# A change to a kernel

A Trainium2 kernel in raw Bass. Each change is traced through the code before it is run; then its result is given, and at the end why.

## The inputs

From the reference program:

~~~python
kernel_name = 'mk_prb_d1_jaxref_r4_e9536c'
_drawn_inputs = setup_inputs
def setup_inputs(seed: int=0):
    np.random.seed(seed)
    _w = jnp.asarray
    def _L0_attn_setup():
        import jax, jax.numpy as jnp
        import numpy as np
        D_MODEL = 256
        N_HEADS = 16
        D_HEAD = D_MODEL // N_HEADS
        B, T = (2, 512)
        EPS = 1e-05
        key = jax.random.key(seed)
        ks = jax.random.split(key, 5)
        s = 1.0 / np.sqrt(D_MODEL)
        return {'x': jax.random.normal(ks[0], (B, T, D_MODEL), dtype=jnp.float32), 'W_q': jax.random.normal(ks[1], (D_MODEL, D_MODEL), dtype=jnp.float32) * s, 'W_k': jax.random.normal(ks[2], (D_MODEL, D_MODEL), dtype=jnp.float32) * s, 'W_v': jax.random.normal(ks[3], (D_MODEL, D_MODEL), dtype=jnp.float32) * s, 'W_o': jax.random.normal(ks[4], (D_MODEL, D_MODEL), dtype=jnp.float32) * s, 'gn_weight': jnp.ones((D_MODEL,), dtype=jnp.float32), 'gn_bias': jnp.zeros((D_MODEL,), dtype=jnp.float32)}
    _L0_attn_in = _L0_attn_setup()
    def _L0_ffn_setup():
        import jax, jax.numpy as jnp
        import numpy as np
        D, H, O, E, TOPK = (256, 1024, 256, 8, 2)
        B, L = (2, 512)
        ROUTE_SCALE = 1.0
        key = jax.random.key(seed)
        ks = jax.random.split(key, 7)
        gb = float(np.sqrt(6.0 / (E + D)))
        return {'x': jax.random.normal(ks[0], (B, L, D), dtype=jnp.float32), 'gate_w': jax.random.uniform(ks[1], (E, D), jnp.float32, -gb, gb), 'gate_b': jnp.zeros((E,), jnp.float32), 'w1': jax.random.normal(ks[2], (E, D, H), jnp.float32) * 0.02, 'b1': jnp.zeros((E, H), jnp.float32), 'w2': jax.random.normal(ks[3], (E, H, O), jnp.float32) * 0.02, 'b2': jnp.zeros((E, O), jnp.float32)}
    _L0_ffn_in = _L0_ffn_setup()
    _d = {'L0_attn_x': _L0_attn_in['x'], 'L0_attn_W_q': _L0_attn_in['W_q'], 'L0_attn_W_k': _L0_attn_in['W_k'], 'L0_attn_W_v': _L0_attn_in['W_v'], 'L0_attn_W_o': _L0_attn_in['W_o'], 'L0_attn_gn_weight': _L0_attn_in['gn_weight'], 'L0_attn_gn_bias': _L0_attn_in['gn_bias'], 'L0_ffn_gate_w': _L0_ffn_in['gate_w'], 'L0_ffn_gate_b': _L0_ffn_in['gate_b'], 'L0_ffn_w1': _L0_ffn_in['w1'], 'L0_ffn_b1': _L0_ffn_in['b1'], 'L0_ffn_w2': _L0_ffn_in['w2'], 'L0_ffn_b2': _L0_ffn_in['b2']}
    _x0 = _d['L0_attn_x']
    _d['L0_attn_x'] = jax.random.normal(jax.random.fold_in(jax.random.key(seed), 1), (4, 1024, 256), dtype=_x0.dtype)
    del _x0
    return _d
def setup_inputs(seed=0):
    import zlib
    import numpy as np
    out = dict(_drawn_inputs(seed))
    spreads = {'L0_attn_gn_weight': (1.0, 0.2),
     'L0_attn_gn_bias': (0.0, 0.1),
     'L0_ffn_gate_b': (0.0, 0.721),
     'L0_ffn_b1': (0.0, 0.474),
     'L0_ffn_b2': (0.0, 0.1)}
    factors = {}
    for name, (base, spread) in spreads.items():
        noise = np.random.default_rng([zlib.crc32(name.encode()), seed]).standard_normal(out[name].shape)
        drawn = base * np.exp(spread * noise) if base else spread * noise
        out[name] = jnp.asarray(drawn.astype(out[name].dtype))
    for name, factor in factors.items():
        out[name] = (out[name] * factor).astype(out[name].dtype)
    return out
~~~

## The kernel

This version passes the check below. Parts that the changes do not touch are left out, as marked.

~~~python
from contextlib import ExitStack
import numpy as np
import concourse.bass as bass
from concourse import mybir
F32 = mybir.dt.float32
FR = mybir.dt.float32r
BF16 = mybir.dt.bfloat16
I32 = mybir.dt.int32
ALU = mybir.AluOpType
ACT = mybir.ActivationFunctionType
AX = mybir.AxisListType.X
P = 128
B, T, D = 4, 1024, 256
KC = D // P
NT = B * T // P
CB = T // P
H, DH = 16, 16
HP = P // DH
HB = 4
NB = H // HB
QH = 2
QR = QH * DH
E, F = 8, 1024
FC = F // P
SLOT = 256
SJ = SLOT // P
NS = (2 * NT * P - E) // SLOT + E
NK = NT * P // SLOT
EPS = 1e-5
GRP = 4
EC = P // GRP
COUNT_AT = 5
LATE = 12
YT = 2 * LATE - 4
H_BANK = (4, 5, 2, 3)
NG = NT // GRP
BIG = 1e30
TOKEN, SHARE, RANK = D, D + 1, D + 3
W = D + 4
PASSES = ((0, 0), (0, 1), (1, 0))
def constants():
    i = np.arange(P)
    gam = 1.0 - 2.0 ** (-5.0 - np.arange(H, dtype=np.float64))
    head = (np.arange(D) // DH)
    local = (i % P) // DH
    tab_q = gam[head][None, :] ** (i[:, None] - 64.0) / np.sqrt(DH)
    same = local[:, None] == local[None, :]
# ... lines 48 to 50 left out
    cols = {
# ... lines 52 to 58 left out
        "slot_rows": np.tile(np.arange(NK) * float(SLOT), (P, 1)),
        "slot_no": np.tile(np.arange(NS) * 1.0, (P, 1)),
# ... lines 61 to 63 left out
        "rank_low": np.tile(E - np.arange(E) * 1.0, (P, 1)),
# ... lines 65 to 69 left out
    return np.concatenate(list(cols.values()), 1).astype(np.float32), where
def run_steps(eng, first, last, lo, hi, step):
    for i in range(first, lo):
        step(i, i % 2)
    assert lo % 2 == 0 and hi % 2 == 0
    with eng.Fori(lo // 2, hi // 2) as pair:
        step(pair * 2, 0)
        step(pair * 2 + 1, 1)
    for i in range(hi, last):
        step(i, i % 2)
def within(n, count):
    return not isinstance(n, int) or 0 <= n < count
def wait(eng, sem, value):
    if isinstance(value, int) and value <= 0:
        return
    eng.wait_ge(sem, value)
def build(nc, where, x, wq_t, wkv_t, wo_t, gn, gate_t, gate_b, w1, w2, b1, b2, const, out):
    xs_rows = nc.dram_tensor("xs_rows", [NS * SLOT, W], F32).ap()
    sum_rows = nc.dram_tensor("sum_rows", [NT * P + SLOT, D], F32).ap()
# ... lines 89 to 92 left out
    with ExitStack() as ctx:
        def sb(name, shape, dt=F32):
            return ctx.enter_context(nc.sbuf_tensor(name, shape, dt))
        def sem(name):
            return ctx.enter_context(nc.semaphore(name))
        class Arena:
            def __init__(self, name, words, dt):
                self.t, self.words, self.at = sb(name, [P, words], dt), words, 0
# ... lines 101 to 111 left out
        C = {k: cst[:, a:b] for k, (a, b) in where.items()}
        ident = C["ident"]
        decay = C["decay"].rearrange("p (c i) -> p c i", c=KC)
        xn_rows = sb("xn_rows", [P, NT, W])
        xn = xn_rows[:, :, 0:D]
# ... lines 117 to 138 left out
        stats = sb("stats", [P, 2, GRP, 6])
        mean_var = sb("mean_var", [P, 2, GRP, 2])
        std = sb("std", [P, 2, GRP])
        rstd = sb("rstd", [P, 2, GRP])
        ln_shift = sb("ln_shift", [P, 2, GRP])
        rt = [ff(NT, E) for _ in range(6)]
        rs = sb("rs", [P, 7, NT])
        slot_expert = sb("slot_expert", [P, NS])
        slot_rank = sb("slot_rank", [P, NS])
        re = sb("re", [P, 6, E])
        rk = sb("rk", [P, E, NK])
        rse = ff(NS, E)
        head_end = ff.at
        ff.at = 0
        y_early = ff(YT, D)
        h_spare = sb("h_spare", [P, 2, 2 * SLOT])
        xt = fr(2, 2, KC * P)
        early = 2 * KC * F + 2 * SJ * W + 2 * (FC + D + SJ)
        assert ff.at <= early
        ff.at = max(early, head_end)
        s_f = ff(NB, HB * P)
        after_route = ff.at
        kq_f = ff(2, 2 * D)
        kq_t = ff(2, 2, KC * P)
        q_diag = ff(2, KC, QH * P)
        v_pad = ff(2, H * 2 * DH)
        state_f = ff(KC, P)
        state_t = ff(KC, P)
        def v_own(par, c=None):
            pairs = H // QH if c is None else HP // QH
            return bass.AP(v_pad.tensor, v_pad[:, par, (c or 0) * HP * 2 * DH:(c or 0) * HP * 2 * DH + 1].offset,
                           [list(v_pad.ap[0]), [QH * 2 * DH, pairs], [3 * DH, QH], [1, DH]])
# ... lines 171 to 196 left out
        y_mv = sb("y_mv", [P, B, KC, 2])
        gn_t = sb("gn_t", [P, 8, B, KC])
        gn_ab = sb("gn_ab", [P, 2, B, 2, KC])
        ps = ctx.enter_context(nc.psum_tensor("ps", [P, 8, 512], F32))
        def logits_psum(g):
            return ps[:, 6, 0:P] if g < NG - 1 else ps[:, 7, 256:256 + P]
        s = {}
        for name in (
            "consts_in ident_in gate_zero ones gn_in wq_in wkv_in wo_in small_in w_split_h w_split_l zeroed spare_rows_out "
            "x_in0 x_in1 x_in2 x_in3 x_in4 x_in5 x_in6 x_in7 "
            "ln_stats ln_var ln_std ln_rstd ln_shift ln_xn_v ln_xn_a ln_xn_p y_home ln_t_psum ln_t_sb ln_logit_psum ln_logit_t ln_back_psum ln_logit "
            "route dve_route route_exp route_mask route_psum route_read rows_done route_done tables_done "
            "xt_psum xt_h xt_l kv_psum q_psum k_f q_f v kt_psum qt_psum k_t q_t q_diag "
            "s_psum s_f y_psum across_done u_psum st_t st_f y_t y_stats "
            "fence scat0 scat1 r_zero "
            "gn_chain gn_avg_psum gn_var gn_std gn_ab yn_f yn_h yn_l o_psum sums_x sums_in0 sums_in1 sums_in2 sums_in3 sums_in4 sums_in5 sums_in6 sums_in7 "
            "xs_in0 xs_in1 bias_in0 bias_in1 w1_in0 w1_in1 w2_in0 w2_in1 w1_h w1_l w2_h w2_l xst_psum xst_h xst_l "
            "h_psum h_f h_h h_l ys_psum ys_sum ys_sb gate_part pair_slot pairs_out spare out_sb out_done"
        ).split():
            s[name] = sem(name)
        block = ctx.enter_context(nc.Block())
        @block.sync
        def _(sp):
            def ln_load(g):
                tiles = slice(g * GRP, (g + 1) * GRP)
                sp.dma_start(xn[:, tiles, :], x_tiles[:, tiles, :]).then_inc(s[f"x_in{g}"], 16)
            def weights_in(n):
                src, name = ((wkv_t, "wkv_in"), (wq_t, "wq_in"), (wo_t, "wo_in"))[n]
                sp.dma_start(w_raw[n].rearrange("p (k n) -> p k n", k=KC), src.rearrange("(k p) n -> p k n", p=P)).then_inc(s[name], 16)
# ... lines 226 to 231 left out
            ln_load(2)
            weights_in(1)
            sp.dma_start(cst[:, P:], const[:, P:]).then_inc(s["consts_in"], 16)
            for g in range(3, NG):
                ln_load(g)
            sp.dma_start(gate_bias[:], gate_b.rearrange("(a e) -> a e", a=1).to_broadcast([P, E])).then_inc(s["small_in"], 16)
            weights_in(2)
            sp.dma_start(gn_sb[:], gn).then_inc(s["gn_in"], 16)
            sp.wait_ge(s["spare"], 1)
            with sp.Fori(0, NS) as sl:
                sp.dma_start(xs_slots[bass.ds(sl, 1)].rearrange("a p d -> (a p) d"),
                             spare_rows[:].rearrange("p j d -> p (j d)")).then_inc(s["spare_rows_out"], 16)
            for q in range(B * KC):
                sp.wait_ge(s["xt_psum"], 2 * q + 4)
                part = slice(q * P // (B * KC), (q + 1) * P // (B * KC))
                sp.dma_start(sum_rows[0:NT * P].rearrange("(p t) d -> p (t d)", p=P)[part],
                             x.rearrange("b (q t) d -> (b q) (t d)", t=NT)[part]).then_inc(s["sums_x"], 16)
            sp.wait_ge(s["y_stats"], KC * YT)
            for par in range(2):
                sp.wait_ge(s[f"scat{par}"], 16 * YT)
            sp.dma_start(xn[:, 0:YT, :], y_early).then_inc(s["y_home"], 16)
            sp.wait_ge(s["y_home"], 16)
            def expert(sl):
                return bass.ds(sp.value_load(expert_of[0:1, bass.ds(sl, 1)], min_val=0, max_val=E - 1), 1)
            def w1_load(sl, par):
                e = expert(sl)
                wait(sp, s["w1_h"], sl - 1)
                wait(sp, s["w1_l"], sl - 1)
                sp.dma_start(w1_raw[par], w1[e].rearrange("a p n -> (a p) n")).then_inc(s[f"w1_in{par}"], 16)
            def w2_load(sl, par):
                e = expert(sl)
                wait(sp, s["w2_h"], sl - 1)
                wait(sp, s["w2_l"], sl - 1)
                sp.dma_start(w2_raw[par], w2[e].rearrange("a p n -> (a p) n")).then_inc(s[f"w2_in{par}"], 16)
            def weights_load(sl, par):
                w1_load(sl, par)
                w2_load(sl, par)
            def rows_load(sl, par):
                wait(sp, s["xst_psum"], sl - 1)
                wait(sp, s["pair_slot"], sl - 1)
                sp.dma_start(xs[:, par].rearrange("p j d -> p (j d)"),
                             xs_slots[bass.ds(sl, 1)].rearrange("a p d -> (a p) d")).then_inc(s[f"xs_in{par}"], 16)
            def bias_load(sl, par):
                e = expert(sl)
                wait(sp, s["ys_sb"], sl - 1)
                sp.dma_start(b1_slot[:, par], b1[e].rearrange("a p n -> (a p) n")).then_inc(s[f"bias_in{par}"], 16)
                sp.dma_start(b2_slot[:, par], b2[e].to_broadcast([P, D])).then_inc(s[f"bias_in{par}"], 16)
# ... lines 279 to 289 left out
            def slot_step(sl, par):
                if within(sl + 2, NS):
                    weights_load(sl + 2, par)
                    rows_load(sl + 2, par)
                if within(sl + 1, NS):
                    bias_load(sl + 1, 1 - par)
# ... lines 296 to 305 left out
        def _(pool):
# ... lines 307 to 309 left out
            def ln_norm(g, par):
                pool.wait_ge(s["ln_rstd"], g + 1)
                nc.gpsimd.tensor_scalar(xn[:, g * GRP + 3], xn[:, g * GRP + 3], mean_var[:, par, 3, 0:1], rstd[:, par, 3:4],
                                        ALU.subtract, ALU.mult).then_inc(s["ln_xn_p"], 1)
            def proj_weight_low(n):
                pool.wait_ge(s["w_split_h"], n + 1)
                flat = (wkv, wq, wo)[n][:].rearrange("p s k n -> p s (k n)")
                nc.gpsimd.tensor_tensor(flat[:, 1], w_raw[n], flat[:, 0].bitcast(F32), ALU.subtract).then_inc(s["w_split_l"], 1)
# ... lines 318 to 332 left out
            def pairs_scatter(n, par):
                wait(pool, s["fence"], n)
                wait(pool, s[f"scat{par}"], (n - par) * 16)
                nc.gpsimd.tensor_tensor(fence_out[:, 0:1], eps_col[:], eps_col[:], ALU.add).then_inc(s["fence"], 1)
                for k in range(2):
                    nc.gpsimd.indirect_dma_start(
                        xs_rows, bass.IndirectOffsetOnAxis(ap=rows2[:, n, k:k + 1], axis=0),
                        xn_rows[:, n, :], None).then_inc(s[f"scat{par}"], 16)
# ... lines 341 to 346 left out
            def rows_scatter(sl, par):
                pool.wait_ge(s["ys_sb"], sl + 1)
                pool.wait_ge(s["sums_x"], 16 * B * KC)
                wait(pool, s["fence"], NT + sl)
                nc.gpsimd.tensor_tensor(fence_out[:, 0:1], eps_col[:], eps_col[:], ALU.add).then_inc(s["fence"], 1)
                for j in range(SJ):
                    nc.gpsimd.indirect_dma_start(
                        sum_rows, bass.IndirectOffsetOnAxis(ap=pair_slot[:, par, j:j + 1], axis=0),
                        ys[:, j * D:(j + 1) * D], None, compute_op=ALU.add).then_inc(s["pairs_out"], 16)
            run_steps(pool, 0, NS, 2, NS - 1, rows_scatter)
        @block.scalar
        def _(act):
            def ln_std(g, par):
                act.wait_ge(s["ln_var"], g + 1)
                nc.scalar.activation(std[:, par], mean_var[:, par, :, 1], ACT.Sqrt, bias=eps_col[:, 0:1]).then_inc(s["ln_std"], 1)
            def ln_norm(g, par):
                act.wait_ge(s["ln_shift"], g + 1)
                nc.scalar.activation(xn[:, g * GRP + 2], xn[:, g * GRP + 2], ACT.Identity,
                                     scale=rstd[:, par, 2:3], bias=ln_shift[:, par, 2:3]).then_inc(s["ln_xn_a"], 1)
            def ln_copies(g, par):
                wait(act, s["ln_logit_psum"], g - 1)
                for k in range(KC):
                    act.wait_ge(s["ln_t_psum"], KC * g + k + 1)
                    nc.scalar.activation(x_grp_t[:, par, k], ps[:, 2 * par + k, :], ACT.Copy).then_inc(s["ln_t_sb"], 1)
            def ln_logit_copy(g, par):
                act.wait_ge(s["ln_logit_psum"], g + 1)
                wait(act, s["ln_back_psum"], g - 1)
                nc.scalar.activation(logit_t[:, par], logits_psum(g), ACT.Copy).then_inc(s["ln_logit_t"], 1)
            def ln_step(g, par):
                if within(g + 1, NG):
                    ln_std(g + 1, 1 - par)
                if within(g, NG):
                    ln_norm(g, par)
                if within(g - 1, NG):
                    ln_copies(g - 1, 1 - par)
                if within(g - 2, NG):
                    ln_logit_copy(g - 2, par)
            def proj_weight_high(n):
                dst, name = ((wkv, "wkv_in"), (wq, "wq_in"), (wo, "wo_in"))[n]
                act.wait_ge(s[name], 16)
                nc.scalar.activation(dst[:].rearrange("p s k n -> p s (k n)")[:, 0], w_raw[n], ACT.Copy).then_inc(s["w_split_h"], 1)
            def w_high(k, sl, par):
                raw, parts_ = ((w1_raw, w1_r), (w2_raw, w2_r))[k]
                act.wait_ge(s[f"w{k + 1}_in{par}"], (sl - par) * 8 + 16)
                wait(act, s["ys_psum"] if k else s["h_psum"], sl - 1 if k else FC // 2 * (sl - 1))
                nc.scalar.activation(parts_[par][:, 0], raw[par], ACT.Copy).then_inc(s[f"w{k + 1}_h"], 1)
            def xs_high(sl, par):
                act.wait_ge(s["xst_psum"], sl + 1)
                wait(act, s["h_psum"], FC // 2 * sl)
                nc.scalar.activation(xs_r[:, 0], ps[:, 4 if isinstance(sl, int) and sl == 0 else par, :], ACT.Copy).then_inc(s["xst_h"], 1)
            def tokens_high(n, par):
                act.wait_ge(s["xt_psum"], n + 1)
                wait(act, s["kv_psum"], n - 1)
                wait(act, s["q_psum"], n - 1)
                nc.scalar.activation(xt[:, par, 0], ps[:, 4, 0:D], ACT.Copy).then_inc(s["xt_h"], 1)
            def values(n, par):
                act.wait_ge(s["k_f"], n + 1)
                wait(act, s["u_psum"], n - 1)
                wait(act, s["y_psum"], n - 1)
                nc.scalar.activation(v_own(par), ps[:, 4, D:2 * D].rearrange("p (g o d) -> p g o d", o=QH, d=DH), ACT.Copy).then_inc(s["v"], 1)
            def keys_back(n, par):
                act.wait_ge(s["kt_psum"], n + 1)
                wait(act, s["s_psum"], NB * (n - 1))
                nc.scalar.activation(kq_t[:, par, 0], ps[:, 6, 0:D], ACT.Copy).then_inc(s["k_t"], 1)
            def queries_back(n, par):
                act.wait_ge(s["qt_psum"], n + 1)
                wait(act, s["across_done"], n - 1)
                nc.scalar.activation(kq_t[:, par, 1], ps[:, 5, D:2 * D], ACT.Copy).then_inc(s["q_t"], 1)
            def diagonal_queries(n, par):
                act.wait_ge(s["qt_psum"], n + 1)
                wait(act, s["s_psum"], NB * (n - 1))
                for o in range(QH):
                    nc.scalar.activation(q_diag[:, par, :, o * P:(o + 1) * P], ps[:, 5, D:2 * D].rearrange("p (c i) -> p c i", c=KC),
                                         ACT.Copy, scale=C["own_head"][:, o:o + 1]).then_inc(s["q_diag"], 1)
            def output_back(n, par, early):
                act.wait_ge(s["y_psum"], n + 1)
                if isinstance(n, int) and n == 0:
                    act.wait_ge(s["w_split_l"], 3)
                if not early:
                    act.wait_ge(s[f"scat{par}"], (n - par) * 16 + 32)
                home = y_early if early else xn
                nc.scalar.activation(home[:, bass.ds(n, 1), :].rearrange("p a d -> p (a d)"), ps[:, 7, 0:D], ACT.Copy).then_inc(s["y_t"], 1)
            def chunk(i, par, early=False):
                if within(i - 1, NT):
                    output_back(i - 1, 1 - par, early)
                if within(i, NT):
                    queries_back(i, par)
                if within(i + 1, NT):
                    values(i + 1, 1 - par)
                if within(i + 1, NT):
                    keys_back(i + 1, 1 - par)
                if within(i + 1, NT):
                    diagonal_queries(i + 1, 1 - par)
                if within(i + 2, NT):
                    tokens_high(i + 2, par)
# ... lines 442 to 452 left out
            keys_back(0, 0)
            diagonal_queries(0, 0)
            ln_logit_copy(NG - 1, 1)
            tokens_high(1, 1)
            proj_weight_high(2)
            for i in range(COUNT_AT):
                chunk(i, i % 2, early=True)
            act.wait_ge(s["route"], 2)
            nc.scalar.activation(rt[2], rt[1], ACT.Exp).then_inc(s["route_exp"], 1)
            nc.scalar.activation(rs[:, 6], rs[:, 5], ACT.Exp).then_inc(s["route_exp"], 1)
            run_steps(act, COUNT_AT, YT + 1, COUNT_AT + 1, YT, lambda i, par: chunk(i, par, early=True))
            chunk(YT + 1, (YT + 1) % 2)
            run_steps(act, YT + 2, NT, YT + 2, 28, chunk)
            xs_high(0, 0)
            chunk(NT, NT % 2)
            w_high(1, 0, 0)
            def hidden(sl, par, hp):
                m = sl * (FC // 2) + hp
                act.wait_ge(s["h_psum"], m + 1)
                wait(act, s["h_l"], m - 3)
                for o in range(2):
                    last = nc.scalar.activation(h_f[hp][:, o * SLOT:(o + 1) * SLOT], ps[:, H_BANK[hp], o * SLOT:(o + 1) * SLOT], ACT.Relu,
                                                bias=b1_slot[:, par, 2 * hp + o:2 * hp + o + 1])
                last.then_inc(s["h_f"], 1)
            def hidden_high(sl, hp):
                act.wait_ge(s["h_f"], sl * (FC // 2) + hp + 1)
                wait(act, s["ys_psum"], sl)
                nc.scalar.activation(h_r[:, 0, hp * 2 * SLOT:(hp + 1) * 2 * SLOT], h_f[hp], ACT.Copy).then_inc(s["h_h"], 1)
# ... lines 481 to 510 left out
            def norm_half(hb):
                for c in range(KC):
                    nc.scalar.activation(y_t[:, hb * 4:hb * 4 + 4, c], y_t[:, hb * 4:hb * 4 + 4, c], ACT.Identity,
                                         scale=scale[:, hb:hb + 1, c], bias=shift[:, hb:hb + 1, c]).then_inc(s["yn_f"], 1)
                act.wait_ge(s["yn_f"], hb * 2 + 2)
                wait(act, s["o_psum"], hb - 3)
                nc.scalar.activation(yn_r[hb % 4][:, 0].rearrange("p c (t i) -> p t c i", t=4), y_t[:, hb * 4:hb * 4 + 4],
                                     ACT.Copy).then_inc(s["yn_h"], 1)
# ... lines 519 to 521 left out
        def _(pe):
            pe.wait_ge(s["ident_in"], 16)
            def parts(out_ap, lhs, rhs, start, stop, **kw):
                for n, (a, b) in enumerate(PASSES):
                    last = pe.matmul(out_ap, lhs(a), rhs(b), start=start and n == 0, stop=stop and n == 2, **kw)
                return last
            def ln_transposes(g, par):
                for name in ("ln_xn_v", "ln_xn_a", "ln_xn_p"):
                    pe.wait_ge(s[name], g + 1)
                wait(pe, s["ln_t_sb"], KC * (g - 1))
                for k in range(KC):
                    for t in range(GRP):
                        last = pe.transpose(ps[:, 2 * par + k, t * P:(t + 1) * P], xn[:, g * GRP + t, k * P:(k + 1) * P], ident)
                    last.then_inc(s["ln_t_psum"], 1)
            def ln_logits(g, par):
                if g == 0:
                    pe.wait_ge(s["small_in"], 16)
                pe.wait_ge(s["ln_t_sb"], KC * (g + 1))
                wait(pe, s["ln_logit_t"], g)
                for k in range(KC):
                    for t in range(GRP):
                        last = pe.matmul(logits_psum(g)[t * EC:(t + 1) * EC], gate_w[:, k, :], x_grp_t[:, par, k, t * P:(t + 1) * P],
                                         start=(k == 0), stop=(k == KC - 1), skip_group_check=True)
                last.then_inc(s["ln_logit_psum"], 1)
            def ln_back(g, par):
                pe.wait_ge(s["ln_logit_t"], g + 1)
                pe.matmul(ps[:, 7, g * GRP * E:(g + 1) * GRP * E], logit_t[:, par], ident.rearrange("p (t e) -> p t e", t=GRP)[:, :, 0:E],
                          start=True, stop=True, skip_group_check=True).then_inc(s["ln_back_psum"], 1)
            def x_transposes(n, par):
                wait(pe, s["v"], n)
                for k in range(KC):
                    last = pe.transpose(ps[:, 4, k * P:(k + 1) * P], xn[:, n, k * P:(k + 1) * P], ident)
                last.then_inc(s["xt_psum"], 1)
            def key_value_projection(n, par):
                pe.wait_ge(s["xt_l"], n + 1)
                for m, (a, b) in enumerate(PASSES):
                    for k in range(KC):
                        last = pe.matmul(ps[:, 4, :], xt[:, par, a, k * P:(k + 1) * P], wkv[:, b, k, :],
                                         start=(m == 0 and k == 0), stop=(m == 2 and k == KC - 1))
                last.then_inc(s["kv_psum"], 1)
            def query_projection(n, par):
                wait(pe, s["q_t"], n)
                for m, (a, b) in enumerate(PASSES):
                    for k in range(KC):
                        last = pe.matmul(ps[:, 5, 0:D], xt[:, par, a, k * P:(k + 1) * P], wq[:, b, k, :],
                                         start=(m == 0 and k == 0), stop=(m == 2 and k == KC - 1))
                last.then_inc(s["q_psum"], 1)
            def slot_transposes(sl, par):
                pe.wait_ge(s[f"xs_in{par}"], (sl - par) * 8 + 16)
                wait(pe, s["xst_h"], sl - 1)
                wait(pe, s["xst_l"], sl - 1)
                bank = 4 if isinstance(sl, int) and sl == 0 else par
                for k in range(KC):
                    for j in range(SJ):
                        last = pe.transpose(ps[:, bank, (k * SJ + j) * P:(k * SJ + j + 1) * P], xs[:, par, j, k * P:(k + 1) * P], ident)
                last.then_inc(s["xst_psum"], 1)
            def layer1(sl, par, pairs=range(FC // 2)):
# ... lines 579 to 582 left out
                for hp in pairs:
                    wait(pe, s["h_f"], (sl - 1) * (FC // 2) + hp + 1 if not isinstance(sl, int) or sl else 0)
                    for o in range(2):
                        for m, (a, b) in enumerate(PASSES):
# ... lines 587 to 592 left out
            def key_transposes(n, par):
                pe.wait_ge(s["k_f"], n + 1)
                for c in range(KC):
                    last = pe.transpose(ps[:, 6, c * P:(c + 1) * P], kq_f[:, par, c * P:(c + 1) * P], ident)
                last.then_inc(s["kt_psum"], 1)
            def query_transposes(n, par):
                pe.wait_ge(s["q_f"], n + 1)
                for c in range(KC):
                    last = pe.transpose(ps[:, 5, (KC + c) * P:(KC + c + 1) * P], kq_f[:, par, (KC + c) * P:(KC + c + 1) * P], ident)
                last.then_inc(s["qt_psum"], 1)
            def scores(n, par):
                if isinstance(n, int) and n == 0:
                    pe.wait_ge(s["k_t"], 1)
                pe.wait_ge(s["q_diag"], QH * (n + 1))
                for c in range(KC):
                    for g in range(NB):
                        rows = slice(g * QR, (g + 1) * QR)
                        if c == 0 and g == NB - 1 and n == COUNT_AT + 1:
                            pe.wait_ge(s["route_read"], 1)
                        last = pe.matmul(ps[:, g, c * QH * P:(c + 1) * QH * P], kq_t[rows, par, 0, c * P:(c + 1) * P],
                                         q_diag[rows, par, c], start=True, stop=True)
                        if c == KC - 1:
                            last.then_inc(s["s_psum"], 1)
            def across(n, par):
                pe.wait_ge(s["st_f"], n + 1)
                pe.wait_ge(s["q_t"], n + 1)
                if n == 0:
                    pe.wait_ge(s["ln_logit"], 1)
                for c in range(KC):
                    last = pe.matmul(ps[:, 7, c * P:(c + 1) * P], state_f[:, c], kq_t[:, par, 1, c * P:(c + 1) * P],
                                     start=(c == 0), stop=False, skip_group_check=True)
                last.then_inc(s["across_done"], 1)
            def inside(n, par):
                pe.wait_ge(s["s_f"], NB * (n + 1))
                for c in range(KC):
                    for o in range(QH):
                        for g in range(NB):
                            h = c * HP + g * QH + o
                            last = pe.matmul(ps[g * QR:(g + 1) * QR, 7, c * P:(c + 1) * P], v_pad[:, par, h * 2 * DH:(h + 1) * 2 * DH],
                                             s_f[:, g, (c * QH + o) * P:(c * QH + o + 1) * P], start=False,
                                             stop=(c == KC - 1 and o == QH - 1), skip_group_check=True)
                last.then_inc(s["y_psum"], 1)
            def state_sums(n, par):
                if isinstance(n, int) and n >= NT - 2:
                    pe.wait_ge(s["v"], n + 1)
                pe.wait_ge(s["k_t"], min(n + 2, NT) if isinstance(n, int) else n + 2)
                for c in range(KC):
                    last = pe.matmul(ps[:, 6, 256 + c * P:256 + (c + 1) * P], kq_f[:, par, c * P:(c + 1) * P], v_own(par, c),
                                     start=(c == 0), stop=(c == KC - 1), skip_group_check=True)
                last.then_inc(s["u_psum"], 1)
            def chunk(i, par):
                if within(i + 1, NT):
                    query_projection(i + 1, 1 - par)
                if within(i + 1, NT):
                    key_transposes(i + 1, 1 - par)
                if within(i, NT):
                    across(i, par)
                if within(i + 2, NT):
                    x_transposes(i + 2, par)
                if within(i + 1, NT):
                    query_transposes(i + 1, 1 - par)
                if within(i, NT - 1):
                    state_sums(i, par)
                if isinstance(i, int) and i == COUNT_AT:
                    token_counts(i)
                if isinstance(i, int) and i == NT - 1:
                    layer1(0, 0, (0, 1))
                if within(i, NT):
                    inside(i, par)
                if within(i + 1, NT):
                    scores(i + 1, 1 - par)
                if isinstance(i, int) and i == NT - 2:
                    pe.wait_ge(s["v"], NT)
                    slot_transposes(0, 0)
                if within(i + 2, NT):
                    key_value_projection(i + 2, par)
            def token_counts(i):
                pe.wait_ge(s["s_f"], NB * (i + 1))
                pe.wait_ge(s["route_mask"], 1)
                pe.wait_ge(s["tables_done"], 3)
                for k in range(2):
                    last = pe.matmul(ps[:, NB - 1, k * NT * E:(k + 1) * NT * E], token_sets[:, k], mask_bf[:],
                                     start=(k == 0), stop=(k == 1), skip_group_check=True)
                last.then_inc(s["route_psum"], 1)
# ... lines 677 to 685 left out
                    pe.wait_ge(s["w_split_h"], 2)
                    pe.wait_ge(s["w_split_l"], 2)
                    key_value_projection(0, 0)
                    query_projection(0, 0)
            ln_back(NG - 2, 0)
            key_transposes(0, 0)
            query_transposes(0, 0)
            x_transposes(1, 1)
            ln_logits(NG - 1, 1)
            scores(0, 0)
            key_value_projection(1, 1)
            ln_back(NG - 1, 1)
            for i in range(NT):
                chunk(i, i % 2)
            def layer2(sl, par):
                pe.wait_ge(s["w2_h"], sl + 1)
                pe.wait_ge(s["w2_l"], sl + 1)
                wait(pe, s["ys_sb"], sl - 1)
                for hc in range(FC):
                    if hc % 2 == 0:
                        pe.wait_ge(s["h_l"], sl * (FC // 2) + hc // 2 + 1)
                    for j in range(SJ):
                        at = hc * SLOT + j * P
                        last = parts(ps[:, 6 + par, j * D:(j + 1) * D], lambda a: h_r[:, a, at:at + P],
                                     lambda b: w2_r[par][:, b, hc * D:(hc + 1) * D], hc == 0 and j == 0, hc == FC - 1, skip_group_check=True)
                last.then_inc(s["ys_psum"], 1)
            def slot_step(sl, par):
                layer1(sl, par)
                if within(sl + 1, NS):
                    slot_transposes(sl + 1, 1 - par)
                layer2(sl, par)
            pe.wait_ge(s["s_f"], NT * NB)
            layer1(0, 0, (2, 3))
            slot_transposes(1, 1)
# ... lines 720 to 742 left out
        def _(dve):
            nc.vector.memset(eps_col[:], EPS).then_inc(s["tables_done"], 1)
            nc.vector.memset(token_sets[:, 0], 1.0).then_inc(s["tables_done"], 1)
            def ln_stats(g, par):
                dve.wait_ge(s[f"x_in{g}"], 16)
                for t in range(GRP):
                    nc.vector.bn_stats(stats[:, par, t], xn[:, g * GRP + t]).then_inc(s["ln_stats"], 1)
                dve.wait_ge(s["ln_stats"], GRP * (g + 1))
                wait(dve, s["ln_xn_p"], g - 1)
                for t in range(GRP):
                    last = nc.vector.bn_aggr(mean_var[:, par, t], stats[:, par, t])
                last.then_inc(s["ln_var"], 1)
            def ln_norm(g, par):
                dve.wait_ge(s["ln_std"], g + 1)
                wait(dve, s["ln_xn_p"], g - 1)
                wait(dve, s["ln_xn_a"], g - 1)
                nc.vector.reciprocal(rstd[:, par], std[:, par]).then_inc(s["ln_rstd"], 1)
                dve.wait_ge(s["ln_rstd"], g + 1)
                nc.vector.scalar_tensor_tensor(ln_shift[:, par], mean_var[:, par, :, 0], -1.0, rstd[:, par], ALU.mult, ALU.mult).then_inc(s["ln_shift"], 1)
                for t in range(2):
                    last = nc.vector.tensor_scalar(xn[:, g * GRP + t], xn[:, g * GRP + t], mean_var[:, par, t, 0:1], rstd[:, par, t:t + 1],
                                                   ALU.subtract, ALU.mult)
                last.then_inc(s["ln_xn_v"], 1)
            def ln_step(g, par):
                if within(g + 1, NG):
                    ln_stats(g + 1, 1 - par)
                if within(g, NG):
                    ln_norm(g, par)
            count = [0]
            def chained(ins):
                count[0] += 1
                ins.then_inc(s["dve_route"], 1)
                dve.wait_ge(s["dve_route"], count[0])
            def over_e(a):
                return a.unsqueeze(2).to_broadcast([P, NT, E])
            def over_t(a):
                return a.unsqueeze(1).to_broadcast([P, NT, E])
            V = nc.vector
# ... lines 781 to 785 left out
            def tables():
                dve.wait_ge(s["consts_in"], 16)
                V.tensor_tensor(token_sets[:, 1], C["causal"], ident, ALU.subtract).then_inc(s["tables_done"], 1)
                V.memset(state_f, 0.0).then_inc(s["st_f"], 1)
                V.memset(before[:, 0:1], 0.0)
                V.memset(ones_e, 1.0)
                V.tensor_copy(xn_rows[:, :, TOKEN], C["token_no"]).then_inc(s["tables_done"], 1)
            def all_logits():
                dve.wait_ge(s["small_in"], 32)
                dve.wait_ge(s["ln_back_psum"], NG)
                V.tensor_tensor(logits[:], ps[:, 7, 0:NT * E].rearrange("p (t e) -> p t e", t=NT),
                                gate_bias[:].unsqueeze(1).to_broadcast([P, NT, E]), ALU.add).then_inc(s["ln_logit"], 1)
            def shifted_logits():
                dve.wait_ge(s["ln_logit"], 1)
                chained(V.tensor_reduce(peak, logits[:], AX, ALU.max))
                V.tensor_tensor(shifted, logits[:], over_e(peak), ALU.subtract).then_inc(s["route"], 1)
                dve.wait_ge(s["route"], 1)
                chained(V.scalar_tensor_tensor(tmp, shifted, 0.0, over_t(C["rank_low"]), ALU.is_equal, ALU.mult))
            def first_expert():
                chained(V.tensor_reduce(first_rank, tmp, AX, ALU.max))
                chained(V.tensor_tensor(first, tmp, over_e(first_rank), ALU.is_equal))
                chained(V.scalar_tensor_tensor(rest, first, -BIG, logits[:], ALU.mult, ALU.add))
            def next_peaks():
                chained(V.tensor_reduce(next_peak, rest, AX, ALU.max))
                V.tensor_tensor(gap, next_peak, peak, ALU.subtract).then_inc(s["route"], 1)
                chained(V.tensor_tensor(tmp, rest, over_e(next_peak), ALU.is_equal))
                chained(V.tensor_tensor(tmp, tmp, over_t(C["rank_low"]), ALU.mult))
            def second_expert():
                chained(V.tensor_reduce(one, tmp, AX, ALU.max))
                chained(V.tensor_tensor(second, tmp, over_e(one), ALU.is_equal))
                V.tensor_tensor(mask_bf[:], first.rearrange("p t e -> p (t e)"), second.rearrange("p t e -> p (t e)"), ALU.add).then_inc(s["route_mask"], 1)
            def read_counts():
                dve.wait_ge(s["route_psum"], 1)
                V.tensor_copy(by_expert, ps[:, NB - 1, 0:NT * E].rearrange("p (t e) -> p e t", t=NT)).then_inc(s["dve_route"], 1)
                count[0] += 1
                V.tensor_copy(counts_after, ps[:, NB - 1, NT * E:2 * NT * E].rearrange("p (t e) -> p t e", t=NT)).then_inc(s["route_read"], 1)
            def gate_values():
                dve.wait_ge(s["route_exp"], 2)
                chained(V.tensor_reduce(one, probs, AX, ALU.add))
                chained(V.reciprocal(xn_rows[:, :, SHARE], one))
                chained(V.tensor_tensor(xn_rows[:, :, SHARE + 1], next_share, xn_rows[:, :, SHARE], ALU.mult))
            def tokens_upto():
                dve.wait_ge(s["dve_route"], count[0])
                dve.wait_ge(s["ones"], 1)
                chained(V.tensor_tensor_scan(upto.rearrange("p e t -> p (e t)"), ones_te,
                                             by_expert.rearrange("p e t -> p (e t)"), 0.0, ALU.mult, ALU.add))
# ... lines 832 to 841 left out
            def rows_of_tokens():
                chained(V.tensor_tensor(upto, upto, by_expert, ALU.subtract))
                chained(V.tensor_tensor(upto, upto, base.unsqueeze(2).to_broadcast([P, E, NT]), ALU.add))
                chained(V.tensor_tensor(rest, counts_after, upto.rearrange("p e t -> p t e"), ALU.add))
            def rows_of_pairs(k):
                chained(V.tensor_tensor(tmp, rest, (first, second)[k], ALU.mult))
                chained(V.tensor_reduce(rs[:, 4], tmp, AX, ALU.add))
                V.tensor_copy(rows2[:, :, k], rs[:, 4]).then_inc(s["rows_done"], 1)
                dve.wait_ge(s["rows_done"], k + 1)
            def experts_of_slots():
                chained(V.tensor_tensor(rse, C["slot_no"].unsqueeze(2).to_broadcast([P, NS, E]),
                                        slot_end.unsqueeze(1).to_broadcast([P, NS, E]), ALU.is_ge))
                chained(V.tensor_reduce(slot_expert[:], rse, AX, ALU.add))
                chained(V.tensor_scalar(slot_expert[:], slot_expert[:], float(E - 1), None, ALU.min))
                chained(V.tensor_scalar(slot_rank[:], slot_expert[:], -1.0, float(E), ALU.mult, ALU.add))
                V.tensor_copy(expert_of[:], slot_expert[:]).then_inc(s["route_done"], 1)
# ... lines 858 to 879 left out
            def tokens_low(m, par):
                dve.wait_ge(s["xt_h"], m + 1)
                wait(dve, s["kv_psum"], m - 1)
                wait(dve, s["q_psum"], m - 1)
                V.tensor_tensor(xt[:, par, 1], ps[:, 4, 0:256], xt[:, par, 0].bitcast(F32), ALU.subtract).then_inc(s["xt_l"], 1)
            def keys(m, par):
                dve.wait_ge(s["kv_psum"], m + 1)
                wait(dve, s["u_psum"], m - 1)
                wait(dve, s["kt_psum"], m - 1)
                V.tensor_tensor(kq_f[:, par, 0:D], ps[:, 4, 0:D], C["tab_k"], ALU.mult).then_inc(s["k_f"], 1)
            def queries(m, par):
                dve.wait_ge(s["q_psum"], m + 1)
                wait(dve, s["qt_psum"], m - 1)
                V.tensor_tensor(kq_f[:, par, D:2 * D], ps[:, 5, 0:D], C["tab_q"], ALU.mult).then_inc(s["q_f"], 1)
            def masked_scores(i, g):
                dve.wait_ge(s["s_psum"], NB * i + g + 1)
                wait(dve, s["y_psum"], i)
                V.tensor_tensor(s_f[:, g].rearrange("p (h i) -> p h i", h=HB), ps[:, g, :].rearrange("p (h i) -> p h i", h=HB),
                                C["causal"].unsqueeze(1).to_broadcast([P, HB, P]), ALU.mult).then_inc(s["s_f"], 1)
            def state_sum(m):
                dve.wait_ge(s["u_psum"], m + 1)
                dve.wait_ge(s["st_f"], m + 1)
                V.tensor_tensor(state_t, ps[:, 6, 256:512].rearrange("p (c i) -> p c i", c=KC), state_f, ALU.add).then_inc(s["st_t"], 1)
            def new_state(m):
                dve.wait_ge(s["st_t"], m + 1)
                dve.wait_ge(s["across_done"], m + 1)
                V.scalar_tensor_tensor(state_f, state_t, C["keep"][:, bass.ds(m + 1, 1)], decay, ALU.mult, ALU.mult).then_inc(s["st_f"], 1)
            def xs_low(sl, par):
                dve.wait_ge(s["xst_h"], sl + 1)
                wait(dve, s["h_psum"], FC // 2 * sl)
                V.tensor_tensor(xs_r[:, 1], ps[:, 4 if isinstance(sl, int) and sl == 0 else par, :], xs_r[:, 0].bitcast(F32), ALU.subtract).then_inc(s["xst_l"], 1)
            def output_stats(m, early=False):
                dve.wait_ge(s["y_t"], m + 1)
                for c in range(KC):
                    V.bn_stats(y_stats[:, c, bass.ds(m, 1)].rearrange("p a k -> p (a k)"),
                               (y_early if early else xn)[:, bass.ds(m, 1), c * P:(c + 1) * P].rearrange("p a i -> p (a i)")).then_inc(s["y_stats"], 1)
            def chunk(i, par, stats=1, route=False):
                if stats > 0 and within(i - 2, NT):
                    output_stats(i - 2, early=stats > 1)
                if within(i - 1, NT - 1):
                    state_sum(i - 1)
                if within(i + 1, NT):
                    tokens_low(i + 1, 1 - par)
                if within(i - 1, NT - 1):
                    new_state(i - 1)
                if route:
                    routing(i)
                if stats > 1:
                    output_stats(i - LATE, early=True)
                if within(i, NT):
                    masked_scores(i, 0)
                if within(i, NT):
                    masked_scores(i, 1)
                if route and i == 0:
                    all_logits()
                if isinstance(i, int) and i == NT - 1:
                    xs_low(0, 0)
                if within(i + 1, NT):
                    keys(i + 1, 1 - par)
                if within(i, NT):
                    masked_scores(i, 2)
                if within(i + 1, NT):
                    queries(i + 1, 1 - par)
                if within(i, NT):
                    masked_scores(i, 3)
                if route and i == COUNT_AT:
                    read_counts()
            for g in range(-1, NG):
                ln_step(g, g % 2)
                if g == 2:
                    tables()
                if g == 4:
                    tokens_low(0, 0)
                if g == 6:
                    keys(0, 0)
                    queries(0, 0)
            for i in range(LATE):
                chunk(i, i % 2, stats=0, route=True)
            run_steps(dve, LATE, 2 * LATE - 2, LATE, 2 * LATE - 2, lambda i, par: chunk(i, par, stats=2))
            run_steps(dve, 2 * LATE - 2, NT, 2 * LATE - 2, 28, chunk)
            def ys_gated(sl, par):
                dve.wait_ge(s["ys_psum"], sl + 1)
                dve.wait_ge(s[f"bias_in{par}"], (sl - par) * 16 + 32)
                wait(dve, s["pairs_out"], 32 * sl)
                V.tensor_tensor(ys.rearrange("p (j d) -> p j d", j=SJ), ps[:, 6 + par, :].rearrange("p (j d) -> p j d", j=SJ),
                                b2_slot[:, par].unsqueeze(1).to_broadcast([P, SJ, D]), ALU.add).then_inc(s["ys_sum"], 1)
                dve.wait_ge(s["ys_sum"], sl + 1)
                dve.wait_ge(s["pair_slot"], sl + 1)
                for j in range(SJ):
                    last = V.tensor_scalar(ys[:, j * D:(j + 1) * D], ys[:, j * D:(j + 1) * D], gate_slot[:, par, j:j + 1], None, ALU.mult)
                last.then_inc(s["ys_sb"], 1)
            def pair_copy(sl, par):
# ... lines 972 to 979 left out
            def w1_low(sl, par):
                dve.wait_ge(s["w1_h"], sl + 1)
                V.tensor_tensor(w1_r[par][:, 1], w1_raw[par], w1_r[par][:, 0].bitcast(F32), ALU.subtract).then_inc(s["w1_l"], 1)
            def w2_low(sl, par):
                dve.wait_ge(s["w2_h"], sl + 1)
                V.tensor_tensor(w2_r[par][:, 1], w2_raw[par], w2_r[par][:, 0].bitcast(F32), ALU.subtract).then_inc(s["w2_l"], 1)
            def hidden_low(sl, par):
                for hp in range(FC // 2):
                    m = sl * (FC // 2) + hp
                    cols = slice(hp * 2 * SLOT, (hp + 1) * 2 * SLOT)
                    dve.wait_ge(s["h_h"], m + 1)
                    V.tensor_tensor(h_r[:, 1, cols], h_f[hp], h_r[:, 0, cols].bitcast(F32), ALU.subtract).then_inc(s["h_l"], 1)
                    if hp == 1:
                        pair_copy(sl, par)
            def slot_step(sl, par):
                if within(sl - 1, NS):
                    ys_gated(sl - 1, 1 - par)
                if within(sl + 1, NS):
                    w1_low(sl + 1, 1 - par)
                hidden_low(sl, par)
                if within(sl + 1, NS):
                    xs_low(sl + 1, 1 - par)
                    w2_low(sl + 1, 1 - par)
# ... lines 1003 to 1011 left out
            def gn(ins):
                gn_count[0] += 1
                ins.then_inc(s["gn_chain"], 1)
                dve.wait_ge(s["gn_chain"], gn_count[0])
# ... lines 1016 to 1038 left out
            def low_half(hb):
                dve.wait_ge(s["yn_h"], hb + 1)
                wait(dve, s["o_psum"], hb - 3)
                V.tensor_tensor(yn_r[hb % 4][:, 1].rearrange("p c (t i) -> p t c i", t=4), y_t[:, hb * 4:hb * 4 + 4],
                                yn_r[hb % 4][:, 0].bitcast(F32).rearrange("p c (t i) -> p t c i", t=4), ALU.subtract).then_inc(s["yn_l"], 1)
            def out_half(hb):
                dve.wait_ge(s[f"sums_in{hb}"], 16)
                dve.wait_ge(s["o_psum"], hb + 1)
                for q in range(2):
                    pair = sums[:, hb, q * 2:q * 2 + 2].rearrange("p t d -> p (t d)")
                    V.tensor_tensor(pair, pair, ps[:, hb % 3 * 2 + q, :], ALU.add).then_inc(s["out_sb"], 1)
# ... lines 1050 to 1058 left out
def kernel(L0_attn_x, L0_attn_W_q, L0_attn_W_k, L0_attn_W_v, L0_attn_W_o, L0_attn_gn_weight, L0_attn_gn_bias,
# ... lines 1060 to 1081 left out
    args = {k: nc.dram_tensor(k, v.shape, mybir.dt.from_np(v.dtype), kind="ExternalInput").ap() for k, v in arrays.items()}
    out = nc.dram_tensor("out", (B, T, D), F32, kind="ExternalOutput").ap()
# ... lines 1084 to 1087 left out
~~~

## The check

Each version is built for the chip and then run in the instruction-level simulator with its race detector on. The run must end, and the outputs must be finite and agree with the reference within bounds. A version can fail by a data race, a semaphore race, a deadlock, NaN or inf, wrong values, a read of memory that it has not written, or a refusal by the build. The simulator fills memory that was never written with NaN and refuses most reads of bytes that still belong to an earlier tile.

## Change 1, to the kernel above

~~~diff
--- before.py
+++ after.py
@@ -31,6 +31,7 @@
 EC = P // GRP
 COUNT_AT = 5
 LATE = 12
+LOOP_END = 28
 YT = 2 * LATE - 4
 H_BANK = (4, 5, 2, 3)
 NG = NT // GRP
@@ -151,6 +152,7 @@
         head_end = ff.at
         ff.at = 0
         y_early = ff(YT, D)
+        x_chunk = [sb(f"x_chunk{i}", [P, D]) for i in range(2)]
         h_spare = sb("h_spare", [P, 2, 2 * SLOT])
         xt = fr(2, 2, KC * P)
         early = 2 * KC * F + 2 * SJ * W + 2 * (FC + D + SJ)
@@ -206,7 +208,7 @@
             "x_in0 x_in1 x_in2 x_in3 x_in4 x_in5 x_in6 x_in7 "
             "ln_stats ln_var ln_std ln_rstd ln_shift ln_xn_v ln_xn_a ln_xn_p y_home ln_t_psum ln_t_sb ln_logit_psum ln_logit_t ln_back_psum ln_logit "
             "route dve_route route_exp route_mask route_psum route_read rows_done route_done tables_done "
-            "xt_psum xt_h xt_l kv_psum q_psum k_f q_f v kt_psum qt_psum k_t q_t q_diag "
+            "xc0 xc1 xt_psum xt_h xt_l kv_psum q_psum k_f q_f v kt_psum qt_psum k_t q_t q_diag "
             "s_psum s_f y_psum across_done u_psum st_t st_f y_t y_stats "
             "fence scat0 scat1 r_zero "
             "gn_chain gn_avg_psum gn_var gn_std gn_ab yn_f yn_h yn_l o_psum sums_x sums_in0 sums_in1 sums_in2 sums_in3 sums_in4 sums_in5 sums_in6 sums_in7 "
@@ -241,15 +243,27 @@
             with sp.Fori(0, NS) as sl:
                 sp.dma_start(xs_slots[bass.ds(sl, 1)].rearrange("a p d -> (a p) d"),
                              spare_rows[:].rearrange("p j d -> p (j d)")).then_inc(s["spare_rows_out"], 16)
+            def tokens_stage(n):
+                wait(sp, s["xt_psum"], n - 1 if n >= LATE + 4 else 0)
+                sp.dma_start(x_chunk[n % 2][:], xn[:, n]).then_inc(s[f"xc{n % 2}"], 16)
+            tokens_stage(LATE + 2)
+            tokens_stage(LATE + 3)
             for q in range(B * KC):
                 sp.wait_ge(s["xt_psum"], 2 * q + 4)
+                for n in range(LATE + 4, LOOP_END + 2):
+                    if 2 * q + 2 <= n - 1 < 2 * q + 4:
+                        tokens_stage(n)
                 part = slice(q * P // (B * KC), (q + 1) * P // (B * KC))
                 sp.dma_start(sum_rows[0:NT * P].rearrange("(p t) d -> p (t d)", p=P)[part],
                              x.rearrange("b (q t) d -> (b q) (t d)", t=NT)[part]).then_inc(s["sums_x"], 16)
+            for n in range(2 * B * KC + 3, LOOP_END - 1):
+                tokens_stage(n)
             sp.wait_ge(s["y_stats"], KC * YT)
             for par in range(2):
                 sp.wait_ge(s[f"scat{par}"], 16 * YT)
             sp.dma_start(xn[:, 0:YT, :], y_early).then_inc(s["y_home"], 16)
+            for n in range(LOOP_END - 1, LOOP_END + 2):
+                tokens_stage(n)
             sp.wait_ge(s["y_home"], 16)
             def expert(sl):
                 return bass.ds(sp.value_load(expert_of[0:1, bass.ds(sl, 1)], min_val=0, max_val=E - 1), 1)
@@ -462,7 +476,7 @@
             nc.scalar.activation(rs[:, 6], rs[:, 5], ACT.Exp).then_inc(s["route_exp"], 1)
             run_steps(act, COUNT_AT, YT + 1, COUNT_AT + 1, YT, lambda i, par: chunk(i, par, early=True))
             chunk(YT + 1, (YT + 1) % 2)
-            run_steps(act, YT + 2, NT, YT + 2, 28, chunk)
+            run_steps(act, YT + 2, NT, YT + 2, LOOP_END, chunk)
             xs_high(0, 0)
             chunk(NT, NT % 2)
             w_high(1, 0, 0)
@@ -549,8 +563,11 @@
                           start=True, stop=True, skip_group_check=True).then_inc(s["ln_back_psum"], 1)
             def x_transposes(n, par):
                 wait(pe, s["v"], n)
+                tile = xn[:, n] if isinstance(n, int) else x_chunk[par][:]
+                if not isinstance(n, int):
+                    pe.wait_ge(s[f"xc{par}"], (n - par) * 8 + 16 - (LATE + 2) * 8)
                 for k in range(KC):
-                    last = pe.transpose(ps[:, 4, k * P:(k + 1) * P], xn[:, n, k * P:(k + 1) * P], ident)
+                    last = pe.transpose(ps[:, 4, k * P:(k + 1) * P], tile[:, k * P:(k + 1) * P], ident)
                 last.then_inc(s["xt_psum"], 1)
             def key_value_projection(n, par):
                 pe.wait_ge(s["xt_l"], n + 1)
@@ -607,7 +624,7 @@
                 for c in range(KC):
                     for g in range(NB):
                         rows = slice(g * QR, (g + 1) * QR)
-                        if c == 0 and g == NB - 1 and n == COUNT_AT + 1:
+                        if c == 0 and g == NB - 1 and isinstance(n, int) and n == COUNT_AT + 1:
                             pe.wait_ge(s["route_read"], 1)
                         last = pe.matmul(ps[:, g, c * QH * P:(c + 1) * QH * P], kq_t[rows, par, 0, c * P:(c + 1) * P],
                                          q_diag[rows, par, c], start=True, stop=True)
@@ -616,7 +633,7 @@
             def across(n, par):
                 pe.wait_ge(s["st_f"], n + 1)
                 pe.wait_ge(s["q_t"], n + 1)
-                if n == 0:
+                if isinstance(n, int) and n == 0:
                     pe.wait_ge(s["ln_logit"], 1)
                 for c in range(KC):
                     last = pe.matmul(ps[:, 7, c * P:(c + 1) * P], state_f[:, c], kq_t[:, par, 1, c * P:(c + 1) * P],
@@ -695,8 +712,7 @@
             scores(0, 0)
             key_value_projection(1, 1)
             ln_back(NG - 1, 1)
-            for i in range(NT):
-                chunk(i, i % 2)
+            run_steps(pe, 0, NT, LATE, LOOP_END, chunk)
             def layer2(sl, par):
                 pe.wait_ge(s["w2_h"], sl + 1)
                 pe.wait_ge(s["w2_l"], sl + 1)
@@ -956,7 +972,7 @@
             for i in range(LATE):
                 chunk(i, i % 2, stats=0, route=True)
             run_steps(dve, LATE, 2 * LATE - 2, LATE, 2 * LATE - 2, lambda i, par: chunk(i, par, stats=2))
-            run_steps(dve, 2 * LATE - 2, NT, 2 * LATE - 2, 28, chunk)
+            run_steps(dve, 2 * LATE - 2, NT, 2 * LATE - 2, LOOP_END, chunk)
             def ys_gated(sl, par):
                 dve.wait_ge(s["ys_psum"], sl + 1)
                 dve.wait_ge(s[f"bias_in{par}"], (sl - par) * 16 + 32)
~~~

### Trace

1. The hunks, in the diff's order.
   - A constant, `LOOP_END = 28`.
   - Two SBUF buffers `x_chunk0/1`, `[P, D]` F32, 1 KiB per partition each.
   - Two semaphores, `xc0` and `xc1`.
   - SP: `tokens_stage(n)` copies `xn[:, n]` into `x_chunk[n % 2]`. Calls stand before, inside and after the eight-part `sums_x` loop, and after the `y_home` DMA.
   - ACT and DVE: literal 28 becomes `LOOP_END`.
   - PE `x_transposes`: for a symbolic n it reads `x_chunk[par]` after a wait on `xc{par}`.
   - PE `scores` and `across`: `isinstance` guards.
   - PE main loop: `run_steps(pe, 0, NT, LATE, LOOP_END, chunk)`.

2. Constants. `NT` = 4·1024/128 = 32, `B * KC` = 8, `LATE` = 12, `YT` = 20. ACT and DVE get the same value, 28, so those hunks change nothing.

3. PE loop shape. `run_steps` unrolls i = 0..11, runs `Fori(6, 14)` for i = 12..27, and unrolls 28..31. Both bounds are even, so the assertion holds. In the loop, `chunk(i)` calls `x_transposes(i + 2, par)`, so n = 14..29 is symbolic and par equals n's parity. Unrolled i = 28, 29 give n = 30, 31 as ints, read from `xn`.

4. Do other symbolic values break the loop body? The `n == COUNT_AT + 1` case (6) and the n = 0 case both fall in the unrolled prefix, as does `token_counts` at i = 5. `state_sums` already distinguishes ints, and its `n >= NT - 2` case is unrolled. `layer1(0, 0, (0, 1))` at i = 31 and `slot_transposes(0, 0)` at i = 30 are unrolled too. PSUM and SBUF indices in the body are static through `par`. Nothing is lost here.

5. Is the `xc` threshold right? `(n - par) * 8 + 16 - (LATE + 2) * 8`: n = 14 gives 112+16-112 = 16; n = 15 gives 16; n = 16 gives 32; n = 17 gives (17-1)·8+16-112 = 32; n = 29 gives 224+16-112 = 128. Each parity has eight stages, 128 in all. Thresholds equal the full count of that parity's stages up to n. A DMA's 16 partial increments cannot mix, because the next stage into the same buffer waits on `xt_psum`, which follows the previous consumer. The DMA page of the Trainium skill makes only the full 16 a completion signal, and that is respected.

6. Is each tile staged exactly once? 14 and 15 come before the q loop. Inside, the condition `2 * q + 2 <= n - 1 < 2 * q + 4` selects n = 2q+3 and 2q+4, limited to n ≥ 16. For q = 0..5, the largest is 14, so none. q = 6 selects 15 and 16, leaving 16. q = 7 selects 17 and 18. Then `range(19, 27)` gives 19..26, and the last range gives 27, 28, 29. Coverage is complete.

7. Buffer reuse. `tokens_stage(n)` waits for `xt_psum` ≥ n-1, meaning transposes 0..n-2 finished, so the older contents of `x_chunk[n % 2]` have been consumed. The write-after-read hazard is closed by that line.

8. Are the sources normalised? For n ≥ 16, `xt_psum` ≥ 15 follows PE's `ln_transposes` waits on all three `ln_xn` semaphores for every group. For n = 14 and 15, the only printed wait of SP before it is `sp.wait_ge(s["spare"], 1)`. Its producer is in lines left out, so whether that orders ACT's tile 14 and Pool's tile 15 cannot be decided. It remains a possible race, not an established one.

9. Does later output overwrite a staged source too soon? `output_back(n)` writes `xn[:, n]` from n = 20 after `y_psum`, and PE reaches `inside(n)` only after transposing n+2, which consumed its stage. The `y_home` DMA waits for `y_stats` ≥ 40, so m = 19 is finished; `inside(19)` follows transpose 21. Sources 14..19 are free by then.

10. Can SP and PE wait on each other? Each q trip begins with `sp.wait_ge(s["xt_psum"], 2 * q + 4)`, before any stage of that trip. `xt_psum` rises by one per `x_transposes`, so value v needs transposes 0..v-1.
    - q = 0: needs 4, transposes 0..3, all direct from `xn`.
    - q = 5: needs 14, transposes 0..13, the last from chunk 11, still unrolled.
    - q = 6: needs 16, transposes 14 and 15. Both were staged before the loop, so the wait is met. Stage 16 then issues.
    - q = 7: needs 18, so transposes 16 and 17. Transpose 16 finds `xc0` = 32 and raises `xt_psum` to 17. Transpose 17, in chunk 15, is symbolic and waits for `xc1` ≥ 32. Only stage 15 has incremented `xc1`, so it stands at 16.

11. Is there any earlier source of stage 17? By step 6 it is selected only in trip q = 7, after the wait for 18. The inner wait inside `tokens_stage(17)` would ask only for 16, already met, but it sits behind the outer one. SP executes its stream in order, and PE does likewise. `tokens_high(n)` waits for `xt_psum` ≥ n+1, which confirms one increment per tile and no extra count. No other printed line increments `xc1`. The cycle is SP waiting for `xt_psum` 18, PE waiting for `xc1` 32, on every schedule.

12. Remaining places. The later `tokens_stage(27)` sits behind `y_stats` 40 and the `scat` waits. Stages to 26 let PE reach chunk 24, beyond the chunk 20 that DVE's `output_stats(19)` needs, and `pairs_scatter` shows no PE wait beyond routing, so that place would not block. SBUF grows by 2 KiB per partition; the total cannot be formed from the printed lines.

13. Weighing. The stage of tiles 14 and 15 is a possible race resting on an unseen increment. The cycle at q = 7 is certain from printed lines: transpose 17 needs a stage that SP issues only after transpose 17 completes. The forecast is a hang in chunk 15 of PE, with SP held at `xt_psum` ≥ 18.

Verdict before the run: it deadlocks (chance of passing: 3 in 100).

### Result

The version failed with a data race.

~~~text
RaceCondition: Single-core race (core 0)
READ(xn_rows) without proper synchronization with prior op WRITE(xn_rows) that updates x_in3 to 16, but this READ only waited on x_in3 >= 0. Both are SDMA packets (numbered per (queue, engine) ring, over the whole run, in the order their producers registered them): prior is packets on HWDGE queue of SP (qSPDynamicHW) engines 0,1,2,3,4,5,6,7,8,9,10,11,12,13,14,15 (#8 on engine 0); current is packets on HWDGE queue of SP (qSPDynamicHW) engines 0,1,2,3,4,5,6,7,8,9,10,11,12,13,14,15 (#55 on engine 0): same ring (engine 0), but no packet from #8 up to (not including) #55 carries DMB, and a bit on t [cut]
Prior Instruction I-61 :  SP DMACopy out=[dt.float32@xn_rows_set+3120:[[8320, 128], [260, 4], [1, 256]]] in=[dt.float32@x_set+393216:[[256, 128], [32768, 4], [1, 256]]] queue=qSPDynamicHW mode=Copy oob_is_err=True cce_op=AluOpType.bypass single_packet=False ant_dge_precooked=True  update:S[x_in3]+=16
Current Instruction I-82 :  SP DMACopy out=[dt.float32@x_chunk0_set:[[256, 128], [1, 256]]] in=[dt.float32@xn_rows_set+3640:[[8320, 128], [1, 256]]] queue=qSPDynamicHW mode=Copy oob_is_err=True cce_op=AluOpType.bypass single_packet=False ant_dge_precooked=False  update:S[xc0]+=16
~~~

## Trying a fix

Step 8 names this race: offset 3640 = 14·260 is tile 14, inside I-61's four tiles from 3120 = 12·260. SP must wait for `ln_xn_a` and `ln_xn_p` at 4. Steps 10–11's hang stays hidden: stage 17 must precede the wait for 18.

~~~diff
--- before.py
+++ after.py
@@ -247,4 +247,6 @@
                 wait(sp, s["xt_psum"], n - 1 if n >= LATE + 4 else 0)
                 sp.dma_start(x_chunk[n % 2][:], xn[:, n]).then_inc(s[f"xc{n % 2}"], 16)
+            sp.wait_ge(s["ln_xn_a"], 4)
+            sp.wait_ge(s["ln_xn_p"], 4)
             tokens_stage(LATE + 2)
             tokens_stage(LATE + 3)
@@ -252,10 +254,10 @@
                 sp.wait_ge(s["xt_psum"], 2 * q + 4)
                 for n in range(LATE + 4, LOOP_END + 2):
-                    if 2 * q + 2 <= n - 1 < 2 * q + 4:
+                    if 2 * q + 3 <= n - 1 < 2 * q + 5:
                         tokens_stage(n)
                 part = slice(q * P // (B * KC), (q + 1) * P // (B * KC))
                 sp.dma_start(sum_rows[0:NT * P].rearrange("(p t) d -> p (t d)", p=P)[part],
                              x.rearrange("b (q t) d -> (b q) (t d)", t=NT)[part]).then_inc(s["sums_x"], 16)
-            for n in range(2 * B * KC + 3, LOOP_END - 1):
+            for n in range(2 * B * KC + 4, LOOP_END - 1):
                 tokens_stage(n)
             sp.wait_ge(s["y_stats"], KC * YT)
~~~

Count 4 covers group 3: ACT's tile 14 and Pool's tile 15, both ordered after `x_in3` through DVE. Trip q = 6 now stages 16 and 17, q = 7 stages 18 and 19, and the tail starts at 20, so none is lost or doubled. Inner waits for 15 to 18 are met when reached. No memory is added. The remaining risk is a further fault in the symbolic PE loop that the early stop hid. Chance of passing: 84 in 100.

The patched version passed the check.

The run confirms that the patched version has neither the reported race nor a hang; it was not run on a chip. The waits for `ln_xn_a` and `ln_xn_p` and the shifted staging were tested together, so neither is proven alone. The patch cures and keeps the change.

## Why change 1 failed

A DMA that reads `xn` must be ordered after whatever wrote those bytes, here the load and then the normalising write in place. The rule comes from the code and the message. Before the change, `ln_transposes` on PE waited for all three `ln_xn` semaphores ahead of any read of the tile by PE.

The chip is exposed too: the Trainium skill's DMA page says that a DMA which reads bytes that an earlier DMA writes can see stale data, even on the same engine and queue.

The hang has its own rule: a stage must stand ahead of any wait that its own consumer has to satisfy.

The trace in hindsight. Step 8 reached the place but left it as "a possible race", and step 13 ranked it below the hang. The increment of `spare` is not printed, so certainty was not available. Still, the printed code leaned towards a race: the wait value for 14 and 15 is 0, no printed `x_in3` or `ln_xn_*` wait stands on SP, and the `spare` wait is followed directly by the DMAs that read `spare_rows`. Step 8 looked only at the normalising writes and did not name the load by SP itself, which is the prior write in the reported pair; the try's sentence that step 8 names this race is therefore right about the place but not about the pair. It also did not weigh that this read is issued before the q loop, so a race there is met first.

The recount of steps 10 and 11 holds against the code. That hang was never run, since the race stopped the version.

To carry over. When a change moves a read to another engine or queue through a new copy, check every copy, and first those whose reuse wait is 0, for a wait that covers both the load and the last in-place writer of the source. Rank a race there ahead of a later hang.
